# A change to a kernel

A Trainium2 kernel in raw Bass. Each change is traced through the code before it is run; then its result is given, and at the end why.

## The reference

~~~python
import numpy as np
import jax
import jax.numpy as jnp
def _softmax(x, axis=-1):
    return jax.nn.softmax(x, axis=axis)
def _gelu(x):
    return jax.nn.gelu(x, approximate=True)
def _silu(x):
    return jax.nn.silu(x)
def _sigmoid(x):
    return jax.nn.sigmoid(x)
def _layernorm(x, axis=-1, eps=1e-05):
    m = jnp.mean(x, axis=axis, keepdims=True)
    v = jnp.var(x, axis=axis, keepdims=True)
    return (x - m) / jnp.sqrt(v + eps)
def _scatter_add(tgt, idx, src, axis=0):
    return tgt.at[idx].add(src)
def _segment_sum(src, seg, n):
    return jax.ops.segment_sum(src, seg, n)
kernel_name = 'mk_seq_postln_d1_jaxref_r4_c0add1'
def setup_inputs(seed: int=0):
    np.random.seed(seed)
    _w = jnp.asarray
    def _L0_attn_setup():
        import jax, jax.numpy as jnp
        import numpy as np
        HIDDEN = 256
        STATE = 16
        BATCH = 4
        SEQ = 1024
        LN_EPS = 1e-05
        key = jax.random.key(seed)
        k_x, k_a, k_b, k_c, k_d = jax.random.split(key, 5)
        x = jax.random.normal(k_x, (BATCH, SEQ, HIDDEN), dtype=jnp.float32)
        A = jax.random.normal(k_a, (STATE, STATE), dtype=jnp.float32) * 0.1
        B = jax.random.normal(k_b, (STATE, HIDDEN), dtype=jnp.float32) * 0.1
        C = jax.random.normal(k_c, (HIDDEN, STATE), dtype=jnp.float32) * 0.1
        D = jax.random.normal(k_d, (HIDDEN, HIDDEN), dtype=jnp.float32) * 0.1
        gamma = jnp.ones((HIDDEN,), dtype=jnp.float32)
        beta = jnp.zeros((HIDDEN,), dtype=jnp.float32)
        return {'x': x, 'A': A, 'B': B, 'C': C, 'D': D, 'gamma': gamma, 'beta': beta}
    _L0_attn_in = _L0_attn_setup()
    def _L0_ffn_setup():
        import jax, jax.numpy as jnp
        import numpy as np
        BLOCK = 16
        _GRID = jnp.array([0.0, 0.5, 1.0, 1.5, 2.0, 3.0, 4.0, 6.0], dtype=jnp.float32)
        _MID = jnp.array([0.25, 0.75, 1.25, 1.75, 2.5, 3.5, 5.0], dtype=jnp.float32)
        def fp4_quant_dequant(x):
            shape = x.shape
            xb = x.reshape(shape[:-1] + (shape[-1] // BLOCK, BLOCK))
            scale = jnp.max(jnp.abs(xb), axis=-1, keepdims=True) / 6.0
            scale = jnp.maximum(scale, jnp.float32(1e-12))
            xn = xb / scale
            idx = jnp.searchsorted(_MID, jnp.abs(xn))
            q = _GRID[idx] * jnp.sign(xn) * scale
            return q.reshape(shape)
        def fp4_linear(x, w):
            xq = fp4_quant_dequant(x)
            wq = fp4_quant_dequant(w)
            return jnp.einsum('bsk,nk->bsn', xq, wq)
        key = jax.random.key(seed)
        k1, k2, k3, k4 = jax.random.split(key, 4)
        H, I = (256, 704)
        x = jax.random.normal(k1, (4, 1024, H), dtype=jnp.float32)
        w_gate = jax.random.normal(k2, (I, H), dtype=jnp.float32) * 0.02
        w_up = jax.random.normal(k3, (I, H), dtype=jnp.float32) * 0.02
        w_down = jax.random.normal(k4, (H, I), dtype=jnp.float32) * 0.02
        return {'x': x, 'w_gate': w_gate, 'w_up': w_up, 'w_down': w_down}
    _L0_ffn_in = _L0_ffn_setup()
    _d = {'L0_attn_x': _L0_attn_in['x'], 'L0_attn_A': _L0_attn_in['A'], 'L0_attn_B': _L0_attn_in['B'], 'L0_attn_C': _L0_attn_in['C'], 'L0_attn_D': _L0_attn_in['D'], 'L0_attn_gamma': _L0_attn_in['gamma'], 'L0_attn_beta': _L0_attn_in['beta'], 'L0_ffn_w_gate': _L0_ffn_in['w_gate'], 'L0_ffn_w_up': _L0_ffn_in['w_up'], 'L0_ffn_w_down': _L0_ffn_in['w_down']}
    _x0 = _d['L0_attn_x']
    _d['L0_attn_x'] = jax.random.normal(jax.random.fold_in(jax.random.key(seed), 1), (4, 2048, 256), dtype=_x0.dtype)
    del _x0
    return _d
def reference(L0_attn_x, L0_attn_A, L0_attn_B, L0_attn_C, L0_attn_D, L0_attn_gamma, L0_attn_beta, L0_ffn_w_gate, L0_ffn_w_up, L0_ffn_w_down):
    def _L0_attn_ref(x, A, B, C, D, gamma, beta):
        import jax, jax.numpy as jnp
        import numpy as np
        HIDDEN = 256
        STATE = 16
        BATCH = 4
        SEQ = 1024
        LN_EPS = 1e-05
        xB = jnp.einsum('bsh,nh->bsn', x, B)
        xD = jnp.einsum('bsh,oh->bso', x, D)
        def step(state, xb_t):
            state = state @ A.T + xb_t
            return (state, state)
        init = jnp.zeros((x.shape[0], A.shape[0]), dtype=x.dtype)
        _, states = jax.lax.scan(step, init, jnp.swapaxes(xB, 0, 1))
        states = jnp.swapaxes(states, 0, 1)
        out = jnp.einsum('bsn,hn->bsh', states, C) + xD
        mu = jnp.mean(out, axis=-1, keepdims=True)
        var = jnp.mean(jnp.square(out - mu), axis=-1, keepdims=True)
        out = (out - mu) * jax.lax.rsqrt(var + LN_EPS) * gamma + beta
        return out
    def _L0_ffn_ref(x, w_gate, w_up, w_down):
        import jax, jax.numpy as jnp
        import numpy as np
        BLOCK = 16
        _GRID = jnp.array([0.0, 0.5, 1.0, 1.5, 2.0, 3.0, 4.0, 6.0], dtype=jnp.float32)
        _MID = jnp.array([0.25, 0.75, 1.25, 1.75, 2.5, 3.5, 5.0], dtype=jnp.float32)
        def fp4_quant_dequant(x):
            shape = x.shape
            xb = x.reshape(shape[:-1] + (shape[-1] // BLOCK, BLOCK))
            scale = jnp.max(jnp.abs(xb), axis=-1, keepdims=True) / 6.0
            scale = jnp.maximum(scale, jnp.float32(1e-12))
            xn = xb / scale
            idx = jnp.searchsorted(_MID, jnp.abs(xn))
            q = _GRID[idx] * jnp.sign(xn) * scale
            return q.reshape(shape)
        def fp4_linear(x, w):
            xq = fp4_quant_dequant(x)
            wq = fp4_quant_dequant(w)
            return jnp.einsum('bsk,nk->bsn', xq, wq)
        gate = fp4_linear(x, w_gate)
        y = fp4_linear(x, w_up)
        h = jax.nn.silu(gate) * y
        return fp4_linear(h, w_down)
    x = L0_attn_x
    x = _layernorm(x + _L0_attn_ref(x, L0_attn_A, L0_attn_B, L0_attn_C, L0_attn_D, L0_attn_gamma, L0_attn_beta), axis=-1)
    x = _layernorm(x + _L0_ffn_ref(x, L0_ffn_w_gate, L0_ffn_w_up, L0_ffn_w_down), axis=-1)
    return x
_drawn_inputs = setup_inputs
def setup_inputs(seed=0):
    import zlib
    import numpy as np
    out = dict(_drawn_inputs(seed))
    spreads = {'L0_attn_gamma': (1.0, 0.2), 'L0_attn_beta': (0.0, 0.1)}
    factors = {}
    for name, (base, spread) in spreads.items():
        noise = np.random.default_rng([zlib.crc32(name.encode()), seed]).standard_normal(out[name].shape)
        drawn = base * np.exp(spread * noise) if base else spread * noise
        out[name] = jnp.asarray(drawn.astype(out[name].dtype))
    for name, factor in factors.items():
        out[name] = (out[name] * factor).astype(out[name].dtype)
    return out
~~~

## The kernel

This version passes the check below. Parts that the changes do not touch are left out, as marked.

~~~python
from contextlib import ExitStack
import concourse.bass as bass
from concourse import mybir
F32 = mybir.dt.float32
F32R = mybir.dt.float32r
ALU = mybir.AluOpType
ACT = mybir.ActivationFunctionType
# ... lines 8 to 13 stand in the diff
LEAST = 1.25 * MAGIC
MIN_SCALE = 1e-12
SIXTH = 1.0 / 6.0
SIXTH_UP = (1.0 + 2.0 ** -22) / 6.0
def ssm_fp4_ffn(nc, x, A, B, C, D, gamma, beta, w_gate, w_up, w_down, out):
    BATCH, SEQ, H = x.shape
    N = A.shape[0]
    FF = w_gate.shape[0]
    KH = H // P
    HALVES = BATCH * SEQ // (P * CHUNK)
# ... lines 24 to 30 stand in the diff
    FB = FF // BLOCK
    FH = FF // 2
    GU = 2 * FF
# ... lines 34 to 46 stand in the diff
            return ctx.enter_context(nc.sbuf_tensor(name, shape, dt))
        def bank(name):
            return ctx.enter_context(nc.psum_tensor(name, [P, 512], F32))
        def sem(name):
            return ctx.enter_context(nc.semaphore(name))
        ident = sb("ident", [P, P])
        neg_half = sb("neg_half", [P, 1])
        eps = sb("eps", [P, 1])
# ... lines 55 to 77 stand in the diff
        xRaw = scratch[:, 2 * W_COLS:].rearrange("p (b k) -> p b k", b=2)
        wAm = sb("wAm", [P, 3, W_COLS // BLOCK])
        used = [0]
        def view(width):
            at = used[0]
            used[0] += width
            assert used[0] <= 2 * W_COLS + 2 * CHUNK * H
            return scratch[:, at:at + width]
        hx = view(2 * FF).rearrange("p (b k) -> p b k", b=2)
# ... lines 87 to 91 left out
        x1p = view(RING * H).rearrange("p (b k) -> p b k", b=RING)
        xb = view(RING * H).rearrange("p (b k) -> p b k", b=RING)
        junk = view(H)
        xtHi = sb("xtHi", [P, 2, KH, P], F32R)
        xtLo = sb("xtLo", [P, 2, KH, P], F32R)
# ... lines 97 to 103 stand in the diff
        sum2 = sb("sum2", [P, CHUNK]); nm2t = sb("nm2t", [P, CHUNK]); ss2 = sb("ss2", [P, CHUNK])
        ve2t = sb("ve2t", [P, CHUNK]); rs2 = sb("rs2", [P, CHUNK])
        sum3 = sb("sum3", [P, CHUNK]); nm3t = sb("nm3t", [P, CHUNK]); ss3 = sb("ss3", [P, CHUNK])
        ve3t = sb("ve3t", [P, CHUNK]); rs3 = sb("rs3", [P, CHUNK])
        xAm = sb("xAm", [P, 4, HB]); xSc = sb("xSc", [P, 4, HB]); xRc = sb("xRc", [P, 4, HB])
        hAm = sb("hAm", [P, 4, FB]); hSc = sb("hSc", [P, 4, FB]); hRc = sb("hRc", [P, 4, FB])
        gate = [bank("gate0"), bank("gate1")]
        up = [bank("up0"), bank("up1")]
        yo = bank("yo")
        tx = bank("tx")
# ... lines 114 to 127 stand in the diff
        s_ldx = [sem(f"s_ldx{r}") for r in range(RING)]
        s_st = [sem(f"s_st{r}") for r in range(RING)]
        s_y = sem("s_y"); s_sq1 = sem("s_sq1"); s_ve1 = sem("s_ve1"); s_pow1 = sem("s_pow1")
        s_u = sem("s_u"); s_xb = sem("s_xb"); s_x1p = sem("s_x1p")
        s_nm2 = sem("s_nm2"); s_sq2 = sem("s_sq2"); s_ve2 = sem("s_ve2"); s_pow2 = sem("s_pow2")
        s_x1 = sem("s_x1"); s_amx = sem("s_amx"); s_xnx = sem("s_xnx"); s_mx = sem("s_mx")
        s_gx = sem("s_gx"); s_qx = sem("s_qx"); s_tx = sem("s_tx"); s_xhi = sem("s_xhi"); s_xlo = sem("s_xlo")
        s_gate = [sem("s_gate0"), sem("s_gate1")]; s_up = [sem("s_up0"), sem("s_up1")]
        s_silu = [sem("s_silu0"), sem("s_silu1")]; s_h = [sem("s_h0"), sem("s_h1")]
        s_amh = sem("s_amh"); s_xnh = sem("s_xnh"); s_mh = sem("s_mh"); s_gh = sem("s_gh"); s_qh = sem("s_qh")
        s_ta = sem("s_ta"); s_tb = sem("s_tb"); s_hia = sem("s_hia"); s_hib = sem("s_hib")
        s_loa = sem("s_loa"); s_lob = sem("s_lob"); s_dn = sem("s_dn")
        s_r = sem("s_r"); s_nm3 = sem("s_nm3"); s_sq3 = sem("s_sq3"); s_ve3 = sem("s_ve3")
        s_pow3 = sem("s_pow3"); s_out = sem("s_out")
        s_xam = sem("s_xam"); s_xsc = sem("s_xsc"); s_xsum = sem("s_xsum")
        s_ham = sem("s_ham"); s_hsc = sem("s_hsc"); s_hsum = sem("s_hsum")
        s_dve = sem("s_dve")
        s_act = sem("s_act")
# ... lines 146 to 169 left out
        def done_dma(h, m):
            return h * (16 * CHUNK // RING) + 16 * (m // RING + 1)
        def w_target(g, low):
            _, what, k, n = W_GROUPS[g]
            src = wbanks[g % 3]
            if what == "gu":
                dst = (wguLo if low else wguHi)[:, :, k * P:(k + n) * P].rearrange("p c (r k) -> p r c k", k=P)
                return dst, src[:, 0:n * KH * P].rearrange("p (r c k) -> p r c k", r=n, c=KH)
            w = wdLo if low else wdHi
            if what == "dA":
                return w[:, 0:KDA, k * P:(k + 1) * P], src[:, :].rearrange("p (c k) -> p c k", k=P)
# ... lines 181 to 186 stand in the diff
            with nc.allow_non_contiguous_dma("small operands"):
                sp.dma_start(aRaw[:, :], A).then_inc(s_small, 16)
                sp.dma_start(bRaw[:, :], B).then_inc(s_small, 16)
                sp.dma_start(cRaw[:, :, :], C.rearrange("(k p) n -> p k n", p=P)).then_inc(s_small, 16)
                sp.dma_start(dRaw[:, :, :], D.rearrange("(k p) d -> p k d", p=P)).then_inc(s_small, 16)
            def load_x(h):
                if h >= 2:
# ... lines 194 to 220 stand in the diff
                j, r = m % CHUNK, m % RING
                tile = h * CHUNK + m
                hh = h + m // CHUNK
                if not isinstance(tile, int) or tile >= RING:
                    sp.wait_ge(s_y, done(h, m - RING))
# ... lines 226 to 232 stand in the diff
                sp.wait_ge(s_out, done(h, m))
                sp.dma_start(out_v[h + m // CHUNK, :, j, :], outTile[:, r, :]).then_inc(s_st[r], 16)
            run(sp, [(load, 0), (store, 6 + RING - 1)])
            for r in range(RING):
                sp.wait_ge(s_st[r], 16 * TILES // RING)
# ... lines 238 to 251 stand in the diff
                pool.wait_ge(s_wam, k + 1)
                nc.gpsimd.tensor_tensor(blocks(wX[:, at:at + n]), blocks(wX[:, at:at + n]),
                                        each_block(wAm[:, 0, b0:b0 + nb], nb), ALU.mult).then_inc(s_wxn, 1)
            def w_scale(k):
                at, n = W_PIECES[k]
# ... lines 257 to 265 left out
            pool.wait_ge(s_bcast, 32)
            pool.wait_ge(s_wlo, len(W_GROUPS))
            def add_beta(h, m):
                r = m % RING
                pool.wait_ge(s_ldx[r], done_dma(h, m))
                nc.gpsimd.tensor_tensor(xb[:, r, :], xTile[:, r, :], beta_b[:, :], ALU.add).then_inc(s_xb, 1)
            def rstd(src, dst, ready, signal):
                def op(h, m):
                    j = m % CHUNK
                    pool.wait_ge(ready, done(h, m))
                    nc.gpsimd.tensor_tensor(dst[:, j:j + 1], src[:, j:j + 1], neg_half[:, :], ALU.pow).then_inc(signal, 1)
# ... lines 277 to 295 left out
            pow3 = rstd(ve3t, rs3, s_ve3, s_pow3)
            run(pool, [(h_norm, 4), (add_beta, 0), (pow1, 0), (x_norm, 1), (h_scale, 4), (x_scale, 1),
# ... lines 298 to 319 stand in the diff
            def xt_copy(u):
                h, t = u // 4, 2 * (u % 4)
                act.wait_ge(s_xt, u + 1)
                src = [yo, up[1]][u % 2][:, :].rearrange("p (t c k) -> p t c k", t=2, c=KH)
                nc.scalar.copy(xT[:, t:t + 2, :, h * P:(h + 1) * P], src).then_inc(s_xtc, 1)
            def w_abs(k):
                at, n = W_PIECES[k]
                act.wait_ge(s_wxn, k + 1)
                nc.scalar.activation(wM[:, at:at + n], wX[:, at:at + n], ACT.Abs, scale=MAGIC).then_inc(s_wm, 1)
            def w_hi(g):
# ... lines 330 to 347 stand in the diff
                act.wait_ge(s_y, done(h, m))
                nc.scalar.activation(junk, yo[:, 0:H], ACT.Square, scale=1.0 / 16.0,
                                     accum_out=ms1[:, j:j + 1]).then_inc(s_sq1, 1)
            def plus_eps(src, dst, scale, ready, signal):
                def op(h, m):
                    j = m % CHUNK
                    act.wait_ge(ready, done(h, m))
                    nc.scalar.activation(dst[:, j:j + 1], src[:, j:j + 1], ACT.Identity, bias=eps[:, :],
                                         scale=scale).then_inc(signal, 1)
                return op
            def neg_mean(src, dst, ready, signal):
                def op(h, m):
                    j = m % CHUNK
                    act.wait_ge(ready, done(h, m))
                    nc.scalar.mul(dst[:, j:j + 1], src[:, j:j + 1], -1.0 / H).then_inc(signal, 1)
                return op
            def spread(buf, ring, mean, dst, ready, signal):
                def op(h, m):
                    j = m % CHUNK
                    act.wait_ge(ready, done(h, m))
                    nc.scalar.activation(junk, buf[:, m % ring, :], ACT.Square, bias=mean[:, j:j + 1],
                                         accum_out=dst[:, j:j + 1]).then_inc(signal, 1)
# ... lines 370 to 373 left out
            def x_hi(h, m):
                act.wait_ge(s_tx, done(h, m))
                nc.scalar.copy(xtHi[:, m % 2, :, :].rearrange("p c k -> p (c k)"), tx[:, 0:H]).then_inc(s_xhi, 1)
# ... lines 377 to 385 left out
            def h_hi_a(h, m):
                act.wait_ge(s_ta, done(h, m))
                nc.scalar.copy(htHi[:, m % 2, 0:KDA, :].rearrange("p c k -> p (c k)"), ta[:, :]).then_inc(s_hia, 1)
            def h_hi_b(h, m):
                act.wait_ge(s_tb, done(h, m))
                nc.scalar.copy(htHi[0:96, m % 2, KDA:, :].rearrange("p c k -> p (c k)"),
                               tb[0:96, 0:2 * P]).then_inc(s_hib, 1)
# ... lines 393 to 403 left out
        def _(dve):
            def own(ins):
                dve_own[0] += 1
                ins.then_inc(s_dve, 1)
                dve.wait_ge(s_dve, dve_own[0])
            dve.wait_ge(s_dT, 1)
            own(nc.vector.tensor_reduce(csum[:, 0:KH], tx[:, :].rearrange("p (c k) -> p c k", c=KH), AX_X, ALU.add))
            own(nc.vector.tensor_scalar(csum[:, KH:2 * KH], csum[:, 0:KH], -1.0 / H, None, ALU.mult))
            for c in range(KH):
                ins = nc.vector.tensor_scalar(dT[:, c, :], tx[:, c * H:(c + 1) * H], csum[:, KH + c:KH + c + 1],
                                              None, ALU.add)
            ins.then_inc(s_dDone, 1)
# ... lines 416 to 426 stand in the diff
                nc.vector.reciprocal(am, up_).then_inc(s_wam, 1)
            def w_round(k):
                at, n = W_PIECES[k]
                wx, wm = wX[:, at:at + n], wM[:, at:at + n]
                dve.wait_ge(s_wm, k + 1)
                own(nc.vector.scalar_tensor_tensor(out=wx, in0=wm, scalar=LEAST, in1=wx, op0=ALU.max, op1=ALU.add))
                nc.vector.scalar_tensor_tensor(out=wm, in0=wm, scalar=LEAST, in1=wx, op0=ALU.max,
                                               op1=ALU.subtract, reverse1=True).then_inc(s_wg, 1)
            def w_lo(g):
                dve.wait_ge(s_whi, g + 1)
# ... lines 437 to 455 stand in the diff
                if k >= 1:
# ... lines 457 to 471 stand in the diff
                dve.wait_ge(s_pow1, done(h, m))
                nc.vector.scalar_tensor_tensor(out=x1p[:, r, :], in0=yo[:, 0:H], scalar=rs1[:, j:j + 1],
                                               in1=gamma_b[:, :], op0=ALU.mult, op1=ALU.mult).then_inc(s_u, 1)
            def add_x(h, m):
                j, r = m % CHUNK, m % RING
# ... lines 477 to 481 left out
            def norm2(h, m):
                j, r = m % CHUNK, m % RING
                dve.wait_ge(s_pow2, done(h, m))
                nc.vector.tensor_scalar(x1[:, j, :], x1p[:, r, :], nm2t[:, j:j + 1], rs2[:, j:j + 1],
                                        ALU.add, ALU.mult).then_inc(s_x1, 1)
# ... lines 487 to 496 left out
            def x_round(h, m):
                v, mg = xq[:, m % 2, :], xm[:, m % 2, :]
                dve.wait_ge(s_mx, done(h, m))
                nc.vector.scalar_tensor_tensor(out=v, in0=mg, scalar=LEAST, in1=v, op0=ALU.max,
                                               op1=ALU.add).then_inc(s_xsum, 1)
# ... lines 502 to 509 left out
            def times_up(a):
                def op(h, m):
                    cols = slice(a * FH, (a + 1) * FH)
# ... lines 513 to 541 left out
            def h_lo_b(h, m):
                dve.wait_ge(s_hib, done(h, m))
                nc.vector.tensor_tensor(htLo[0:96, m % 2, KDA:, :].rearrange("p c k -> p (c k)"), tb[0:96, 0:2 * P],
                                        as_f32(htHi[0:96, m % 2, KDA:, :]).rearrange("p c k -> p (c k)"),
                                        ALU.subtract).then_inc(s_lob, 1)
# ... lines 547 to 552 left out
            def norm3(h, m):
# ... lines 554 to 556 left out
                if not isinstance(tile, int) or tile >= RING:
                    dve.wait_ge(s_st[r], done_dma(h, m - RING))
                nc.vector.tensor_scalar(outTile[:, r, :], x1[:, j, :], nm3t[:, j:j + 1], rs3[:, j:j + 1],
                                        ALU.add, ALU.mult).then_inc(s_out, 1)
# ... lines 561 to 564 left out
        def _(pe):
            pe.wait_ge(s_small, 64)
            pe.wait_ge(s_const, 2)
            for c in range(KH):
                for k in range(KH):
                    ins = nc.tensor.transpose(tx[:, c * H + k * P:c * H + (k + 1) * P],
                                              dRaw[:, k, c * P:(c + 1) * P], ident[:, :])
            ins.then_inc(s_dT, 1)
            for k in range(KH):
                ins = nc.tensor.transpose(ta[0:N, k * P:(k + 1) * P], cRaw[:, k, :], ident[:, :])
            ins.then_inc(s_dT, 1)
            def pw(e):
# ... lines 577 to 596 stand in the diff
                                 start=True, stop=True).then_inc(s_g, 1)
            def x_transposes(u):
                h, t = u // 4, 2 * (u % 4)
                if t == 0:
                    pe.wait_ge(s_xload[h % 2], 16 * (h // 2 + 1))
                if u >= 2:
                    pe.wait_ge(s_xtc, u - 1)
                to = [yo, up[1]][u % 2]
                for q in range(2 * KH):
                    ins = nc.tensor.transpose(to[:, q * P:(q + 1) * P],
                                              xRaw[:, h % 2, (t * KH + q) * P:(t * KH + q + 1) * P], ident[:, :])
                ins.then_inc(s_xt, 1)
            def w_transposes(g):
                piece, what, k, n = W_GROUPS[g]
                pe.wait_ge(s_wq, piece + 1)
                if g >= 3:
                    pe.wait_ge(s_wlo, g - 2)
                to = wbanks[g % 3]
                if what == "gu":
                    for q in range(n * KH):
                        at = k * H + q * P
                        ins = nc.tensor.transpose(to[:, q * P:(q + 1) * P], wM[:, at:at + P], ident[:, :])
                else:
                    for q, (row, rows) in enumerate(KD[:KDA] if what == "dA" else KD[KDA:]):
# ... lines 621 to 675 stand in the diff
                if not isinstance(tile, int) or tile >= 1:
                    pe.wait_ge(s_xlo, done(h, m - 1))
                for c in range(KH):
                    ins = nc.tensor.transpose(tx[:, c * P:(c + 1) * P], xm[:, m % 2, c * P:(c + 1) * P], ident[:, :])
                ins.then_inc(s_tx, 1)
            def ffn_up(banks, weights_at, ready, signal, a):
                def op(h, m):
                    tile = h * CHUNK + m
                    cols = slice(weights_at + a * FH, weights_at + (a + 1) * FH)
# ... lines 685 to 687 left out
                    split_products(banks[a][:, 0:FH],
                                   [((xtHi[:, m % 2, c, :], xtLo[:, m % 2, c, :]),
                                     (wguHi[:, c, cols], wguLo[:, c, cols])) for c in range(KH)]).then_inc(signal[a], 1)
                return op
            def h_turn_a(h, m):
# ... lines 693 to 696 left out
                for q, (row, rows) in enumerate(KD[:KDA]):
                    ins = nc.tensor.transpose(ta[0:rows, q * P:(q + 1) * P], hm[:, m % 2, row:row + rows], ident[:, :])
                ins.then_inc(s_ta, 1)
            def h_turn_b(h, m):
# ... lines 701 to 704 left out
                for q, (row, rows) in enumerate(KD[KDA:]):
                    ins = nc.tensor.transpose(tb[0:rows, q * P:(q + 1) * P], hm[:, m % 2, row:row + rows], ident[:, :])
# ... lines 707 to 744 left out
~~~

## The check

Each version is built for the chip and then run in the instruction-level simulator with its race detector on. The run must end, and the outputs must be finite and agree with the reference within bounds. A version can fail by a data race, a semaphore race, a deadlock, NaN or inf, wrong values, a read of memory that it has not written, or a refusal by the build. The simulator fills memory that was never written with NaN and refuses most reads of bytes that still belong to an earlier tile.

## Change 1, to the kernel above

~~~diff
--- before.py
+++ after.py
@@ -8,6 +8,7 @@
 AX_X = mybir.AxisListType.X
 P = 128
 CHUNK = 8
+SUPER = 8
 BLOCK = 16
 LN_EPS = 1e-5
 MAGIC = float(2 ** 22)
@@ -24,7 +25,12 @@
     TILES = HALVES * CHUNK
     CHUNKS = BATCH * SEQ // CHUNK
     CPB = SEQ // CHUNK
-    ROUNDS = CPB.bit_length() - 1
+    SPB = CPB // SUPER
+    SUPERS = BATCH * SPB
+    ROUNDS = SPB.bit_length() - 1
+    LOG_C = CHUNK.bit_length() - 1
+    LOG_S = SUPER.bit_length() - 1
+    SQUARES = LOG_C + LOG_S + ROUNDS
     PAIRS = CHUNKS // 512
     BPP = BATCH // PAIRS
     HB = H // BLOCK
@@ -34,13 +40,17 @@
     KD = [(0, 128), (128, 128), (256, 128), (384, 128), (512, 96), (608, 96)]
     KDA = 4
     NKD = len(KD)
-    assert CHUNK * N == P and H == 2 * P and FF == 704 and PAIRS == 2 and 2 * GU // P == 22
+    assert CHUNK * N == P and SUPER == CHUNK and SUPERS == P and H == 2 * P and FF == 704 and PAIRS == 2 and 2 * GU // P == 22
     WG_ROWS = GU // P
     W_COLS = WG_ROWS * H + KH * FF
     W_PIECES = [(0, 3 * H), (3 * H, 3 * H), (6 * H, 3 * H), (9 * H, 2 * H),
                 (WG_ROWS * H, FF), (WG_ROWS * H + FF, FF)]
     W_GROUPS = [(0, "gu", 0, 2), (1, "gu", 2, 2), (1, "gu", 4, 2), (2, "gu", 6, 2), (2, "gu", 8, 1),
                 (3, "gu", 9, 2), (4, "dA", 0, 0), (4, "dB", 0, 0), (5, "dA", 1, 0), (5, "dB", 1, 0)]
+    STATES_AFTER = {4 * KH * b + 4 * KH + 1: b for b in range(BATCH - 1)}
+    GROUPS_FROM = max(STATES_AFTER)
+    LAST_AFTER = {u + 2: b for u, b in STATES_AFTER.items()}
+    ABS_AFTER = {9: (0, 1, 2), 13: (3,), 17: (4, 5)}
     RING = 4
     with ExitStack() as ctx:
         def sb(name, shape, dt=F32):
@@ -55,23 +65,27 @@
         gamma_b = sb("gamma_b", [P, H])
         beta_b = sb("beta_b", [P, H])
         dT = sb("dT", [P, KH, H])
-        cPad = sb("cPad", [P, CHUNK, H])
+        cStack = sb("cStack", [3 * N, H], F32R)
         wguHi = sb("wguHi", [P, KH, GU], F32R)
         wguLo = sb("wguLo", [P, KH, GU], F32R)
         wdHi = sb("wdHi", [P, NKD, H], F32R)
         wdLo = sb("wdLo", [P, NKD, H], F32R)
         xT = sb("xT", [P, CHUNK, KH, CHUNKS])
-        states = sb("states", [P, CHUNKS])
+        statesHi = sb("statesHi", [P, CHUNKS], F32R)
+        statesLo = sb("statesLo", [P, CHUNKS], F32R)
         dRaw = sb("dRaw", [P, KH, H])
         cRaw = sb("cRaw", [P, KH, N])
         aRaw = sb("aRaw", [N, N])
         bRaw = sb("bRaw", [N, H])
-        cT = sb("cT", [N, H])
         csum = sb("csum", [P, 4])
-        power = sb("power", [N, 2 * (3 + ROUNDS), N])
+        power = sb("power", [N, 2 * SQUARES, N])
         qRev = sb("qRev", [N, CHUNK + 1, N])
         gPad = sb("gPad", [P, KH, 2 * P - N])
-        carry = sb("carry", [N, BATCH, CPB + 1])
+        sRev = sb("sRev", [N, 2 * SUPER, N])
+        fLast = sb("fLast", [N, CHUNKS])
+        eLast = sb("eLast", [N, SUPERS])
+        carry = sb("carry", [N, BATCH, SPB + 1])
+        enter = sb("enter", [P, SUPERS])
         scratch = sb("scratch", [P, 2 * W_COLS + 2 * CHUNK * H])
         wX = scratch[:, 0:W_COLS]
         wM = scratch[:, W_COLS:2 * W_COLS]
@@ -97,7 +111,10 @@
         htHi = sb("htHi", [P, 2, NKD, P], F32R)
         htLo = sb("htLo", [P, 2, NKD, P], F32R)
         xtTile = sb("xtTile", [P, RING, KH, P])
-        stTile = sb("stTile", [P, RING, P])
+        stTile = sb("stTile", [3 * N, RING, P], F32R)
+        qPad = xtTile[:, :, :, :].rearrange("p b c k -> p (b c) k")
+        cHi = xtHi[0:N, 0, :, :].rearrange("p c k -> p (c k)")
+        cLo = xtLo[0:N, 0, :, :].rearrange("p c k -> p (c k)")
         xTile = view(RING * H).rearrange("p (b k) -> p b k", b=RING)
         outTile = view(RING * H).rearrange("p (b k) -> p b k", b=RING)
         ms1 = sb("ms1", [P, CHUNK]); ve1t = sb("ve1t", [P, CHUNK]); rs1 = sb("rs1", [P, CHUNK])
@@ -114,14 +131,16 @@
         ta = bank("ta")
         tb = bank("tb")
         wbanks = [ta, tb, tx]
-        s_small = sem("s_small"); s_bcast = sem("s_bcast"); s_wload = sem("s_wload")
+        s_small = sem("s_small"); s_bcast = sem("s_bcast")
+        s_wload = [sem(f"s_wload{q}") for q in range(4)]
         s_xload = [sem("s_xload0"), sem("s_xload1")]
-        s_const = sem("s_const"); s_cpad0 = sem("s_cpad0"); s_cpad = sem("s_cpad")
-        s_dT = sem("s_dT"); s_dSum = sem("s_dSum"); s_dDone = sem("s_dDone")
+        s_const = sem("s_const"); s_qpad0 = sem("s_qpad0"); s_qpad = sem("s_qpad"); s_cstack = sem("s_cstack")
+        s_dT = sem("s_dT"); s_dDone = sem("s_dDone")
         s_pw = sem("s_pw"); s_pwc = sem("s_pwc"); s_g = sem("s_g"); s_gc = sem("s_gc")
         s_xt = sem("s_xt"); s_xtc = sem("s_xtc")
-        s_loc = sem("s_loc"); s_locc = sem("s_locc"); s_rnd = sem("s_rnd"); s_rndc = sem("s_rndc")
-        s_in = sem("s_in"); s_states = sem("s_states")
+        s_loc = sem("s_loc"); s_last = sem("s_last"); s_ent0 = sem("s_ent0"); s_elast = sem("s_elast")
+        s_rnd = sem("s_rnd"); s_rndc = sem("s_rndc"); s_ent = sem("s_ent"); s_entc = sem("s_entc")
+        s_st_ps = sem("s_st_ps"); s_sthi = sem("s_sthi"); s_states = sem("s_states")
         s_wam = sem("s_wam"); s_wxn = sem("s_wxn"); s_wm = sem("s_wm"); s_wg = sem("s_wg")
         s_wq = sem("s_wq"); s_wt = sem("s_wt"); s_whi = sem("s_whi"); s_wlo = sem("s_wlo")
         s_ld = [sem(f"s_ld{r}") for r in range(RING)]
@@ -181,6 +200,10 @@
             return w[0:96, KDA:, k * P:(k + 1) * P], src[0:96, 0:2 * P].rearrange("p (c k) -> p c k", k=P)
         def as_f32(ap):
             return ap.bitcast(F32)
+        def last_chunks(c):
+            return fLast[:, :].rearrange("p (b s c) -> p b s c", b=BATCH, c=SUPER)[:, :, :, c]
+        def to_sup(ap):
+            return ap.rearrange("p (b s) -> p b s", b=BATCH)
         block = ctx.enter_context(nc.Block())
         @block.sync
         def _(sp):
@@ -194,27 +217,38 @@
                     sp.wait_ge(s_xt, 4 * (h - 1))
                 sp.dma_start(xRaw[:, h % 2, :], x_v[h].rearrange("p t d -> p (t d)")).then_inc(s_xload[h % 2], 16)
             load_x(0)
+            load_x(1)
             wg = wX[:, 0:WG_ROWS * H].rearrange("p (r k) -> p r k", k=H)
             full = FF // P
             part = FF - full * P
-            sp.dma_start(wg[:, 0:full, :], w_gate[0:full * P, :].rearrange("(r p) k -> p r k", p=P)).then_inc(s_wload, 16)
-            sp.dma_start(wg[0:part, full, :], w_gate[full * P:FF, :]).then_inc(s_wload, 16)
-            sp.dma_start(wg[part:P, full, :], w_up[0:P - part, :]).then_inc(s_wload, 16)
-            load_x(1)
+            rows3 = W_PIECES[0][1] // H
+            def gate_rows(a, b):
+                return w_gate[a * P:b * P, :].rearrange("(r p) k -> p r k", p=P)
+            sp.dma_start(wg[:, 0:rows3, :], gate_rows(0, rows3)).then_inc(s_wload[0], 16)
+            sp.dma_start(wg[:, rows3:full, :], gate_rows(rows3, full)).then_inc(s_wload[1], 16)
+            sp.dma_start(wg[0:part, full, :], w_gate[full * P:FF, :]).then_inc(s_wload[1], 16)
+            sp.dma_start(wg[part:P, full, :], w_up[0:P - part, :]).then_inc(s_wload[1], 16)
+            load_x(2)
             sp.dma_start(wg[:, full + 1:WG_ROWS, :],
-                         w_up[P - part:FF, :].rearrange("(r p) k -> p r k", p=P)).then_inc(s_wload, 16)
+                         w_up[P - part:FF, :].rearrange("(r p) k -> p r k", p=P)).then_inc(s_wload[2], 16)
+            load_x(3)
             sp.dma_start(wX[:, WG_ROWS * H:].rearrange("p (r k) -> p r k", k=FF),
-                         w_down.rearrange("(r p) k -> p r k", p=P)).then_inc(s_wload, 16)
+                         w_down.rearrange("(r p) k -> p r k", p=P)).then_inc(s_wload[3], 16)
             sp.dma_start(gamma_b[:, :], gamma.unsqueeze(0).to_broadcast([P, H])).then_inc(s_bcast, 16)
             sp.dma_start(beta_b[:, :], beta.unsqueeze(0).to_broadcast([P, H])).then_inc(s_bcast, 16)
-            sp.wait_ge(s_cpad0, 1)
             sp.wait_ge(s_dDone, 2)
-            for t in range(CHUNK):
-                r = CHUNK - 1 - t
-                sp.dma_start(cPad[N * r:N * r + N, t, :], cT[:, :]).then_inc(s_cpad, 16)
-            for h in range(2, HALVES):
+            for q, part_ in enumerate((cHi, cLo, cHi)):
+                sp.dma_start(as_f32(cStack[N * q:N * q + N, :]), as_f32(part_)).then_inc(s_cstack, 16)
+            sp.wait_ge(s_qpad0, 1)
+            sp.wait_ge(s_gc, KH)
+            for c in range(SUPER):
+                r = SUPER - 1 - c
+                sp.dma_start(qPad[N * r:N * r + N, c, :],
+                             qRev[:, 0:CHUNK, :].rearrange("p a n -> p (a n)")).then_inc(s_qpad, 16)
+            for h in range(4, HALVES):
                 load_x(h)
             sp.wait_ge(s_states, PAIRS)
+            sp.wait_ge(s_sthi, PAIRS)
             sp.wait_ge(s_xtc, 4 * HALVES)
             sp.wait_ge(s_wlo, len(W_GROUPS))
             def load(h, m):
@@ -226,7 +260,9 @@
                     sp.wait_ge(s_xb, done(h, m - RING))
                 cols = bass.ds(hh * P, P)
                 sp.dma_start(xtTile[:, r, :, :], xT[:, j, :, cols]).then_inc(s_ld[r], 16)
-                sp.dma_start(stTile[:, r, :], states[:, cols]).then_inc(s_ld[r], 16)
+                rows = slice(N * (CHUNK - 1 - j), N * (CHUNK - j))
+                for q, part_ in enumerate((statesHi, statesHi, statesLo)):
+                    sp.dma_start(as_f32(stTile[N * q:N * q + N, r, :]), as_f32(part_[rows, cols])).then_inc(s_ld[r], 16)
                 sp.dma_start(xTile[:, r, :], x_v[hh, :, j, :]).then_inc(s_ldx[r], 16)
             def store(h, m):
                 j, r = m % CHUNK, m % RING
@@ -238,14 +274,15 @@
         @block.gpsimd
         def _(pool):
             nc.gpsimd.memset(ident[:, :], 0.0).then_inc(s_const, 1)
-            nc.gpsimd.memset(cPad[:, :, :], 0.0).then_inc(s_cpad0, 1)
             nc.gpsimd.memset(neg_half[:, :], -0.5)
             nc.gpsimd.memset(eps[:, :], LN_EPS)
             nc.gpsimd.memset(gPad[:, :, P:], 0.0)
             nc.gpsimd.memset(carry[:, :, 0:1], 0.0)
+            nc.gpsimd.memset(sRev[:, SUPER + 1:, :], 0.0)
             pool.wait_ge(s_const, 1)
             nc.gpsimd.affine_select(out=ident[:, :], in_=ident[:, :], compare_op=ALU.not_equal, fill=1.0,
                                     base=0, pattern=[[-1, P]], channel_multiplier=1).then_inc(s_const, 1)
+            nc.gpsimd.memset(qPad, 0.0).then_inc(s_qpad0, 1)
             def w_norm(k):
                 at, n = W_PIECES[k]
                 b0, nb = at // BLOCK, n // BLOCK
@@ -298,22 +335,28 @@
                        (pow2, 0), (pow3, 6)])
         @block.scalar
         def _(act):
-            def power_copy(k, dst, cols, signal=s_pwc):
+            def power_copy(k, dst, cols):
                 act.wait_ge(s_pw, k)
-                nc.scalar.copy(dst, yo[0:N, cols[0]:cols[1]].rearrange("p (a n) -> p a n", n=N)).then_inc(signal, 1)
+                nc.scalar.copy(dst, up[0][0:N, cols[0]:cols[1]].rearrange("p (a n) -> p a n", n=N)).then_inc(s_pwc, 1)
+            def powers(e):
+                if e == 0:
+                    power_copy(1, power[:, 1:2, :], (0, N))
+                    power_copy(1, qRev[:, CHUNK - 1:CHUNK, :], (0, N))
+                    return
+                power_copy(e + 1, power[:, 2 * e:2 * e + 2, :], (0, 2 * N))
+                if e == LOG_C:
+                    power_copy(e + 1, sRev[:, SUPER - 1:SUPER, :], (N, 2 * N))
+                if e <= LOG_C + LOG_S:
+                    rev, e0 = (qRev, e) if e <= LOG_C else (sRev, e - LOG_C)
+                    n_new = 2 ** (e0 - 1)
+                    power_copy(e + 1, rev[:, CHUNK - 2 ** e0:CHUNK - n_new, :], (2 * N, (2 + n_new) * N))
             act.wait_ge(s_small, 64)
             act.wait_ge(s_const, 2)
             nc.scalar.copy(power[:, 0, :], aRaw[:, :]).then_inc(s_pwc, 1)
             nc.scalar.copy(qRev[:, CHUNK, :], ident[0:N, 0:N]).then_inc(s_pwc, 1)
-            power_copy(1, power[:, 1:2, :], (0, N))
-            nc.scalar.copy(qRev[:, 7:8, :], yo[0:N, 0:N].rearrange("p (a n) -> p a n", n=N)).then_inc(s_pwc, 1)
-            for e in range(1, 4):
-                n_new = 2 ** (e - 1)
-                power_copy(e + 1, power[:, 2 * e:2 * e + 2, :], (0, 2 * N))
-                j0 = CHUNK - 2 ** e
-                power_copy(e + 1, qRev[:, j0:j0 + n_new, :], (2 * N, (2 + n_new) * N))
-            for e in range(4, 3 + ROUNDS):
-                power_copy(e + 1, power[:, 2 * e:2 * e + 2, :], (0, 2 * N))
+            nc.scalar.copy(sRev[:, SUPER, :], ident[0:N, 0:N]).then_inc(s_pwc, 1)
+            for e in range(LOG_C + 1):
+                powers(e)
             for c in range(KH):
                 act.wait_ge(s_g, c + 1)
                 nc.scalar.copy(gPad[:, c, 0:P], gate[c][:, 0:P]).then_inc(s_gc, 1)
@@ -330,18 +373,28 @@
                 act.wait_ge(s_wt, g + 1)
                 dst, src = w_target(g, 0)
                 nc.scalar.copy(dst, src).then_inc(s_whi, 1)
-            wk, wg_ = 0, 0
+            def last_states(b):
+                act.wait_ge(s_loc, b + 1)
+                cols = slice(b % BPP * CPB, (b % BPP + 1) * CPB)
+                nc.scalar.copy(fLast[:, b * CPB:(b + 1) * CPB], gate[b // BPP][0:N, cols]).then_inc(s_last, 1)
             for u in range(4 * HALVES):
                 xt_copy(u)
-                if u % 3 == 2 and wk < len(W_PIECES):
-                    w_abs(wk)
-                    wk += 1
-            while wk < len(W_PIECES):
-                w_abs(wk)
-                wk += 1
-            while wg_ < len(W_GROUPS):
-                w_hi(wg_)
-                wg_ += 1
+                if LOG_C + 1 + u < SQUARES:
+                    powers(LOG_C + 1 + u)
+                for k in ABS_AFTER.get(u, ()):
+                    w_abs(k)
+                if u in LAST_AFTER:
+                    last_states(LAST_AFTER[u])
+                if u >= GROUPS_FROM:
+                    w_hi(u - GROUPS_FROM)
+            for g in range(4 * HALVES - GROUPS_FROM, len(W_GROUPS)):
+                w_hi(g)
+            last_states(BATCH - 1)
+            act.wait_ge(s_ent0, 1)
+            nc.scalar.copy(eLast[:, :], up[0][0:N, 0:SUPERS]).then_inc(s_elast, 1)
+            for p in range(PAIRS):
+                act.wait_ge(s_st_ps, p + 1)
+                nc.scalar.copy(statesHi[:, p * 512:(p + 1) * 512], gate[p][:, :]).then_inc(s_sthi, 1)
             act.wait_ge(s_wlo, len(W_GROUPS))
             def mean_square(h, m):
                 j = m % CHUNK
@@ -416,11 +469,16 @@
             dve.wait_ge(s_dT, 2)
             own(nc.vector.tensor_reduce(csum[0:N, 0:1], ta[0:N, 0:H], AX_X, ALU.add))
             own(nc.vector.tensor_scalar(csum[0:N, 1:2], csum[0:N, 0:1], -1.0 / H, None, ALU.mult))
-            nc.vector.tensor_scalar(cT[:, :], ta[0:N, 0:H], csum[0:N, 1:2], None, ALU.add).then_inc(s_dDone, 1)
+            own(nc.vector.tensor_scalar(cHi, ta[0:N, 0:H], csum[0:N, 1:2], None, ALU.add))
+            nc.vector.scalar_tensor_tensor(out=cLo, in0=ta[0:N, 0:H], scalar=csum[0:N, 1:2], in1=as_f32(cHi),
+                                           op0=ALU.add, op1=ALU.subtract).then_inc(s_dDone, 1)
             def w_scales(k):
                 at, n = W_PIECES[k]
                 b0, nb = at // BLOCK, n // BLOCK
                 am, sc, up_ = (wAm[:, q, b0:b0 + nb] for q in range(3))
+                for q, (first, count) in enumerate(((0, 1), (1, 3), (2, 1), (4, 1))):
+                    if k == first:
+                        dve.wait_ge(s_wload[q], 16 * count)
                 own(nc.vector.tensor_reduce(am, blocks(wX[:, at:at + n]), AX_X, ALU.max, apply_absolute_value=True))
                 nc.vector.tensor_scalar(sc, am, SIXTH, MIN_SCALE, ALU.mult, ALU.max)
                 own(nc.vector.tensor_scalar(up_, am, SIXTH_UP, MIN_SCALE, ALU.mult, ALU.max))
@@ -437,19 +495,17 @@
                 hi, _ = w_target(g, 0)
                 dst, src = w_target(g, 1)
                 nc.vector.tensor_tensor(dst, src, as_f32(hi), ALU.subtract).then_inc(s_wlo, 1)
-            def local(p):
-                dve.wait_ge(s_loc, p + 1)
-                nc.vector.tensor_copy(states[:, p * 512:(p + 1) * 512], gate[p][:, :])
-                nc.vector.tensor_copy(carry[:, p * BPP:(p + 1) * BPP, 1:],
-                                      gate[p][0:N, :].rearrange("p (b c) -> p b c", b=BPP)).then_inc(s_locc, 1)
-            def doubling(k, p):
+            def add_within():
+                dve.wait_ge(s_rnd, 1)
+                dve.wait_ge(s_last, BATCH)
+                nc.vector.tensor_tensor(carry[:, :, 1:], to_sup(up[0][0:N, P:2 * P]), last_chunks(SUPER - 1),
+                                        ALU.add).then_inc(s_rndc, 1)
+            def doubling(k):
                 d = 2 ** k
-                dve.wait_ge(s_rnd, k * PAIRS + p + 1)
-                cur = carry[:, p * BPP:(p + 1) * BPP, 1 + d:]
-                add = up[0] if p == 0 else tb
-                nc.vector.tensor_tensor(cur, cur, add[0:N, :].rearrange("p (b c) -> p b c", b=BPP)[:, :, 0:CPB - d],
+                dve.wait_ge(s_rnd, k + 2)
+                cur = carry[:, :, 1 + d:]
+                nc.vector.tensor_tensor(cur, cur, to_sup(up[0][0:N, P:2 * P])[:, :, 0:SPB - d],
                                         ALU.add).then_inc(s_rndc, 1)
-            dve.wait_ge(s_wload, 80)
             for k in range(len(W_PIECES) + 1):
                 if k < len(W_PIECES):
                     w_scales(k)
@@ -457,15 +513,16 @@
                     w_round(k - 1)
             for g in range(len(W_GROUPS)):
                 w_lo(g)
+            add_within()
+            for k in range(ROUNDS):
+                doubling(k)
+            dve.wait_ge(s_ent, 1)
+            nc.vector.tensor_copy(enter[:, :], up[0][:, 0:SUPERS]).then_inc(s_entc, 1)
             for p in range(PAIRS):
-                local(p)
-            for k in range(ROUNDS):
-                for p in range(PAIRS):
-                    doubling(k, p)
-            for p in range(PAIRS):
-                dve.wait_ge(s_in, p + 1)
-                st = states[:, p * 512:(p + 1) * 512]
-                nc.vector.tensor_tensor(st, st, gate[p][:, :], ALU.add).then_inc(s_states, 1)
+                dve.wait_ge(s_sthi, p + 1)
+                cols = slice(p * 512, (p + 1) * 512)
+                nc.vector.tensor_tensor(statesLo[:, cols], gate[p][:, :], as_f32(statesHi[:, cols]),
+                                        ALU.subtract).then_inc(s_states, 1)
             dve.wait_ge(s_bcast, 32)
             def scale_gamma(h, m):
                 j, r = m % CHUNK, m % RING
@@ -577,20 +634,29 @@
                 return power[:, 2 * e, :]
             def pwT(e):
                 return power[:, 2 * e + 1, :]
-            nc.tensor.transpose(yo[0:N, 0:N], aRaw[:, :], ident[0:N, 0:N]).then_inc(s_pw, 1)
-            pe.wait_ge(s_pwc, 4)
-            copies = 4
-            for e in range(1, 3 + ROUNDS):
-                nc.tensor.matmul(yo[0:N, 0:N], pwT(e - 1), pw(e - 1), start=True, stop=True)
-                ins = nc.tensor.matmul(yo[0:N, N:2 * N], pw(e - 1), pwT(e - 1), start=True, stop=True)
-                if e <= 3:
-                    n_new = 2 ** (e - 1)
-                    ins = nc.tensor.matmul(yo[0:N, 2 * N:(2 + n_new) * N], pw(e - 1),
-                                           qRev[:, CHUNK - n_new:CHUNK, :].rearrange("p a n -> p (a n)"),
+            copies = [3]
+            def powers(e):
+                pe.wait_ge(s_pwc, copies[0])
+                if e == 0:
+                    nc.tensor.transpose(up[0][0:N, 0:N], aRaw[:, :], ident[0:N, 0:N]).then_inc(s_pw, 1)
+                    copies[0] += 2
+                    return
+                nc.tensor.matmul(up[0][0:N, 0:N], pwT(e - 1), pw(e - 1), start=True, stop=True)
+                ins = nc.tensor.matmul(up[0][0:N, N:2 * N], pw(e - 1), pwT(e - 1), start=True, stop=True)
+                copies[0] += 1
+                if e == LOG_C:
+                    copies[0] += 1
+                if e <= LOG_C + LOG_S:
+                    rev, e0 = (qRev, e) if e <= LOG_C else (sRev, e - LOG_C)
+                    n_new = 2 ** (e0 - 1)
+                    ins = nc.tensor.matmul(up[0][0:N, 2 * N:(2 + n_new) * N], pw(e - 1),
+                                           rev[:, CHUNK - n_new:CHUNK, :].rearrange("p a n -> p (a n)"),
                                            start=True, stop=True)
+                    copies[0] += 1
                 ins.then_inc(s_pw, 1)
-                copies += 2 if e <= 3 else 1
-                pe.wait_ge(s_pwc, copies)
+            for e in range(LOG_C + 1):
+                powers(e)
+            pe.wait_ge(s_pwc, copies[0])
             for c in range(KH):
                 nc.tensor.matmul(gate[c][:, 0:P], bRaw[:, c * P:(c + 1) * P],
                                  qRev[:, 1:CHUNK + 1, :].rearrange("p a n -> p (a n)"),
@@ -621,55 +687,75 @@
                         at = WG_ROWS * H + k * FF + row
                         ins = nc.tensor.transpose(to[0:rows, q * P:(q + 1) * P], wM[:, at:at + rows], ident[:, :])
                 ins.then_inc(s_wt, 1)
-            def chunk_states(p):
+            def chunk_states(b):
+                if b == 0:
+                    pe.wait_ge(s_gc, KH)
+                pe.wait_ge(s_xtc, 4 * KH * (b + 1))
                 for t in range(CHUNK):
                     for c in range(KH):
-                        ins = nc.tensor.matmul(gate[p][:, :], gPad[:, c, N * t:N * t + P],
-                                               xT[:, t, c, p * 512:(p + 1) * 512],
-                                               start=(t == 0 and c == 0), stop=(t == CHUNK - 1 and c == KH - 1))
+                        ins = nc.tensor.matmul(gate[b // BPP][:, b % BPP * CPB:(b % BPP + 1) * CPB],
+                                               gPad[:, c, N * t:N * t + P], xT[:, t, c, b * CPB:(b + 1) * CPB],
+                                               start=(t == 0 and c == 0), stop=(t == CHUNK - 1 and c == KH - 1),
+                                               skip_group_check=True)
                 ins.then_inc(s_loc, 1)
-            for u in range(2 * HALVES):
+            def flat(ap):
+                return ap.rearrange("p a n -> p (a n)")
+            for u in range(4 * HALVES):
                 x_transposes(u)
-            pe.wait_ge(s_gc, KH)
-            pe.wait_ge(s_xtc, 2 * HALVES)
-            chunk_states(0)
-            for u in range(2 * HALVES, 4 * HALVES):
-                x_transposes(u)
-            pe.wait_ge(s_xtc, 4 * HALVES)
-            chunk_states(1)
-            pe.wait_ge(s_dDone, 2)
-            for g in range(len(W_GROUPS)):
+                if LOG_C + 1 + u < SQUARES:
+                    powers(LOG_C + 1 + u)
+                if u in STATES_AFTER:
+                    chunk_states(STATES_AFTER[u])
+                if u == GROUPS_FROM:
+                    pe.wait_ge(s_dDone, 2)
+                if u >= GROUPS_FROM:
+                    w_transposes(u - GROUPS_FROM)
+            for g in range(4 * HALVES - GROUPS_FROM, len(W_GROUPS)):
                 w_transposes(g)
+            chunk_states(BATCH - 1)
+            pe.wait_ge(s_last, BATCH)
+            pe.wait_ge(s_pwc, copies[0])
+            for c in range(SUPER - 1):
+                ins = nc.tensor.matmul(up[0][:, 0:SUPERS], flat(sRev[:, 2 + c:2 + c + SUPER, :]), last_chunks(c),
+                                       start=(c == 0), stop=(c == SUPER - 2), skip_group_check=True)
+            ins.then_inc(s_ent0, 1)
+            pe.wait_ge(s_elast, 1)
+            nc.tensor.matmul(up[0][0:N, P:2 * P], pwT(LOG_C), eLast[:, :], start=True, stop=True,
+                             skip_group_check=True).then_inc(s_rnd, 1)
+            for k in range(ROUNDS):
+                pe.wait_ge(s_rndc, k + 1)
+                nc.tensor.matmul(up[0][0:N, P:2 * P], pwT(LOG_C + LOG_S + k), carry[:, :, 1:], start=True, stop=True,
+                                 skip_group_check=True).then_inc(s_rnd, 1)
+            pe.wait_ge(s_rndc, ROUNDS + 1)
+            nc.tensor.matmul(up[0][:, 0:SUPERS], flat(sRev[:, 1:1 + SUPER, :]), carry[:, :, 0:SPB], start=False,
+                             stop=True, skip_group_check=True).then_inc(s_ent, 1)
+            pe.wait_ge(s_entc, 1)
+            pe.wait_ge(s_qpad, 16 * SUPER)
+            for p in range(PAIRS):
+                cols = gate[p][:, :].rearrange("p (s c) -> p s c", c=SUPER)
+                for c in range(SUPER):
+                    ins = nc.tensor.matmul(cols[:, :, c], qPad[:, c, :], enter[:, p * SUPERS // PAIRS:(p + 1) * SUPERS // PAIRS],
+                                           start=False, stop=True, skip_group_check=True)
+                ins.then_inc(s_st_ps, 1)
+            pe.wait_ge(s_states, PAIRS)
             pe.wait_ge(s_wlo, len(W_GROUPS))
-            pe.wait_ge(s_locc, PAIRS)
-            for k in range(ROUNDS):
-                for p in range(PAIRS):
-                    if k >= 1:
-                        pe.wait_ge(s_rndc, (k - 1) * PAIRS + p + 1)
-                    nc.tensor.matmul((up[0] if p == 0 else tb)[0:N, :], pwT(3 + k),
-                                     carry[:, p * BPP:(p + 1) * BPP, 1:], start=True, stop=True).then_inc(s_rnd, 1)
-            for p in range(PAIRS):
-                pe.wait_ge(s_rndc, (ROUNDS - 1) * PAIRS + p + 1)
-                nc.tensor.matmul(gate[p][:, :], qRev[:, 0:CHUNK, :].rearrange("p a n -> p (a n)"),
-                                 carry[:, p * BPP:(p + 1) * BPP, 0:CPB], start=True, stop=True).then_inc(s_in, 1)
-            pe.wait_ge(s_states, PAIRS)
-            pe.wait_ge(s_cpad, 16 * CHUNK)
+            pe.wait_ge(s_cstack, 48)
             def split_products(to, terms):
                 passes = [(l, r) for (lh, ll), (rh, rl) in terms for l, r in ((lh, rh), (lh, rl), (ll, rh))]
                 for q, (l, r) in enumerate(passes):
                     ins = nc.tensor.matmul(to, l, r, start=(q == 0), stop=(q == len(passes) - 1))
                 return ins
             def layer(h, m):
-                j, r = m % CHUNK, m % RING
+                r = m % RING
                 tile = h * CHUNK + m
-                pe.wait_ge(s_ld[r], 2 * done_dma(h, m))
+                pe.wait_ge(s_ld[r], 4 * done_dma(h, m))
                 if not isinstance(tile, int) or tile >= 6:
                     pe.wait_ge(s_r, done(h, m - 6))
                 elif tile >= 1:
                     pe.wait_ge(s_u, done(h, m - 1))
                 for c in range(KH):
                     nc.tensor.matmul(yo[:, 0:H], xtTile[:, r, c, :], dT[:, c, :], start=(c == 0), stop=False)
-                nc.tensor.matmul(yo[:, 0:H], stTile[:, r, :], cPad[:, j, :], start=False, stop=True).then_inc(s_y, 1)
+                nc.tensor.matmul(yo[:, 0:H], stTile[:, r, :], cStack[:, :], start=False, stop=True).then_inc(s_y, 1)
             def x_turn(h, m):
                 tile = h * CHUNK + m
                 pe.wait_ge(s_qx, done(h, m))
~~~

### Trace

1. The hunks in diff order.
 - Constants: `SUPER`, `SPB`, `SUPERS`, `SQUARES`, and the schedule tables `STATES_AFTER`, `LAST_AFTER`, `ABS_AFTER`.
 - Buffers: `cPad`, `cT` and `states` go; `cStack`, `statesHi/Lo`, `sRev`, `fLast`, `eLast`, `enter` and a smaller `carry` come. `qPad` aliases `xtTile`; `cHi`/`cLo` alias `xtHi`/`xtLo`.
 - Semaphores: four `s_wload`, plus `s_qpad*`, `s_cstack`, `s_last`, `s_ent*`, `s_elast`, `s_st_ps`, `s_sthi`.
 - Sync: split weight loads, `cStack` and `qPad` DMAs, four loads per tile on `s_ld`.
 - Pool: memsets of `sRev` and `qPad`.
 - Scalar: `powers`, `last_states`, `eLast` and `statesHi` copies.
 - Vector: `cHi`/`cLo`, per-piece load waits, `add_within`, `doubling`, `enter`, `statesLo`.
 - Tensor: powers move to `up[0]`; chunk states per batch; two-level scan in `up[0]`; correction added into `gate[p]`; `layer` uses `cStack`.

2. Constants. There are 8192 rows, so CHUNKS = 1024, HALVES = 8, CPB = 256, SPB = 32, SUPERS = 128, ROUNDS = 5, SQUARES = 11, PAIRS = 2 and BPP = 2. `STATES_AFTER` is {9:0, 17:1, 25:2}, `GROUPS_FROM` is 25, and `LAST_AFTER` is {11:0, 19:1, 27:2}. Space per partition: about 13 KiB leaves (`cPad` 8, `states` 4, `cT` 1) and 3.5 KiB comes off `carry`; about 16 KiB arrives (`cStack` 1, `statesHi/Lo` 8, `sRev` 1, `fLast` 4, small ones 1). No growth.

3. Do the power copies count alike on both engines? Three initial copies give `copies = [3]`. e=0 adds 2, e=1 and 2 add 2 each, e=3 adds 3 (the pair, `sRev[7]`, `qRev[0:4]`), e=4..6 add 2, e=7..10 add 1. Scalar issues the same numbers. `sRev[7]` takes columns N:2N at e=3, (A^8)^T; e=4..6 fill `sRev` slots 6, 4:6 and 0:4. The counts agree.

4. Can the interleaved loop deadlock? `load_x(2)` needs `s_xt` 4 and `load_x(3)` needs 8, both reachable from the first two halves. Scalar at u=9 needs pieces 0..2, whose loads follow at latest `load_x(2)`; `w_round(0)` needs only the first `w_abs`. Pieces 4 and 5 come at u=17, after `load_x(3)`. `load_x(4)` waits for `s_dDone` 2, `s_gc` 2, the Pool memset and `s_xt` 12, none dependent on u=16. `last_states(0)` at Scalar u=11 needs `s_loc` 1, issued by TensorE after u=9 with `s_xtc` 8. No cycle appears.

5. Do the aliases race? `qPad` is zeroed, then DMAs wait on `s_qpad0`, and TensorE waits `s_qpad` 128 before reading. `load` overwrites `xtTile` only after `s_states` 2 and `s_sthi` 2, which follow the last `qPad` matmul. `cHi`/`cLo` are read by the `cStack` DMAs after `s_dDone` 2, and `layer` waits `s_cstack` 48 before tile work can reach `xtHi`. Closed.

6. Does the tile read match? `load` adds one `xtTile` and three `stTile` DMAs, 64 per tile on `s_ld[r]`, and `layer` waits `4 * done_dma`. Rows `N*(7-j)` are the position j slots; Hi·cHi + Hi·cLo + Lo·cHi is the split product. That agrees.

7. Bank access: does `last_states(0)` read `gate[0]` while `chunk_states(1)` writes it? The latter waits `s_xtc` 16, which comes from `xt_copy(15)`, behind `last_states(0)` on Scalar's FIFO queue. After `chunk_states(3)`, `pe.wait_ge(s_last, BATCH)` precedes more writes. The final reads of `gate[p]` follow `s_st_ps`, then `s_sthi`. Closed.

8. Does the correction really add to the local states? Its lines are `nc.tensor.matmul(cols[:, :, c], qPad[:, c, :], ..., start=False, stop=True, skip_group_check=True)`, so the result depends on the written-bits of `gate[p]`. The previous writers are `chunk_states(b)` into `gate[b // BPP][:, b % BPP * CPB:...]`, with `start=(t == 0 and c == 0)`.
 - For b=0: `gate[0]` columns 0:256, start at t=0, c=0, then fifteen accumulations. Its bits are set.
 - For b=1: same bank, columns 256:512, and its first matmul again has start=True. The Trainium skill's PSUM page states that such a matmul clears the bits, not the data, of the whole 2 KiB bank on the quadrants it writes. The output has 128 partitions, so all four quadrants lose the bits of columns 0:256; b=1's later matmuls set only 256:512.
 - `gate[1]` gets the same from b=2 and b=3.

 No later matmul touches the bank before the correction. For p=0, c=0, columns 0, 8, ..., 504 are addressed: those below 256 have the bit clear and are overwritten, those from 256 add. After c=7 every column of batch 0 holds only the entering-state term; batch 2 likewise in `gate[1]`.

9. Could `last_states` save the local part? It copies only partitions 0:16 into `fLast`, used for the scan, so the data reaching `statesHi` and `statesLo` is still the overwritten bank. `skip_group_check=True` changes no bit.

10. The same question for `up[0]`. The seven `sRev` matmuls build columns 0:128 on 128 partitions, started at c=0. Then six matmuls with start=True write `up[0][0:N, P:2 * P]` (one plus five rounds), each clearing quadrant 0 over the whole bank. The last one, `up[0][:, 0:SUPERS]` with `start=False`, therefore overwrites partitions 0..31 and adds on 32..127. The entering states of in-super positions 7 and 6 lose their within-super sum. A second fault of the same kind.

11. Size of the loss. For batches 0 and 2 the states lack their own chunk's inputs. With B and C near 0.1 and 256 inputs, an `xB` entry is around 1.6, so the missing C-term is around 0.6 against an `xD` of about 1.6. That is far beyond rounding, yet all values stay finite: the overwritten words hold real products, and `rstd` still sees positive variances.

12. Weighing. Waits, counts and aliases close. The clearing is fixed by TensorE's program order, so it happens on every schedule, and no semaphore or race is involved. Nothing printed resets the bits or re-adds the local states. The forecast is finite but wrong outputs, chiefly for batches 0 and 2; the remaining doubt is in the builder's handling of the new float32r DMA and operand forms.

Verdict before the run: it gives wrong values (chance of passing: 9 in 100).

### Result

The version gave wrong values.

~~~text
output 0 (4, 2048, 256): relative error 2.028e-01 (under 2e-2 is asked for); farthest at (2, 749, 109): 1.2579725980758667 for -0.7670381665229797
~~~

## Trying a fix

Steps 8 and 10 found it. Output 0's farthest element, (2, 749, 109), is in batch 2, whose written-bits in `gate[1]` batch 3's start clears. Row 749 is position 5 of its super-chunk, so step 10's fault spares its entering state; both are mended.

~~~diff
--- before.py
+++ after.py
@@ -499,5 +499,5 @@
                 dve.wait_ge(s_rnd, 1)
                 dve.wait_ge(s_last, BATCH)
-                nc.vector.tensor_tensor(carry[:, :, 1:], to_sup(up[0][0:N, P:2 * P]), last_chunks(SUPER - 1),
+                nc.vector.tensor_tensor(carry[:, :, 1:], to_sup(up[1][0:N, P:2 * P]), last_chunks(SUPER - 1),
                                         ALU.add).then_inc(s_rndc, 1)
             def doubling(k):
@@ -505,5 +505,5 @@
                 dve.wait_ge(s_rnd, k + 2)
                 cur = carry[:, :, 1 + d:]
-                nc.vector.tensor_tensor(cur, cur, to_sup(up[0][0:N, P:2 * P])[:, :, 0:SPB - d],
+                nc.vector.tensor_tensor(cur, cur, to_sup(up[1][0:N, P:2 * P])[:, :, 0:SPB - d],
                                         ALU.add).then_inc(s_rndc, 1)
             for k in range(len(W_PIECES) + 1):
@@ -696,5 +696,5 @@
                         ins = nc.tensor.matmul(gate[b // BPP][:, b % BPP * CPB:(b % BPP + 1) * CPB],
                                                gPad[:, c, N * t:N * t + P], xT[:, t, c, b * CPB:(b + 1) * CPB],
-                                               start=(t == 0 and c == 0), stop=(t == CHUNK - 1 and c == KH - 1),
+                                               start=(b % BPP == 0 and t == 0 and c == 0), stop=(t == CHUNK - 1 and c == KH - 1),
                                                skip_group_check=True)
                 ins.then_inc(s_loc, 1)
@@ -721,9 +721,9 @@
             ins.then_inc(s_ent0, 1)
             pe.wait_ge(s_elast, 1)
-            nc.tensor.matmul(up[0][0:N, P:2 * P], pwT(LOG_C), eLast[:, :], start=True, stop=True,
+            nc.tensor.matmul(up[1][0:N, P:2 * P], pwT(LOG_C), eLast[:, :], start=True, stop=True,
                              skip_group_check=True).then_inc(s_rnd, 1)
             for k in range(ROUNDS):
                 pe.wait_ge(s_rndc, k + 1)
-                nc.tensor.matmul(up[0][0:N, P:2 * P], pwT(LOG_C + LOG_S + k), carry[:, :, 1:], start=True, stop=True,
+                nc.tensor.matmul(up[1][0:N, P:2 * P], pwT(LOG_C + LOG_S + k), carry[:, :, 1:], start=True, stop=True,
                                  skip_group_check=True).then_inc(s_rnd, 1)
             pe.wait_ge(s_rndc, ROUNDS + 1)
~~~

The first batch's start clears each gate bank once; the second batch overwrites its still-clear columns, then accumulates, so both keep their bits for the correction. The scan rounds move to `up[1]`, which is free because `chunk_states(3)` waits for `s_xtc` 32, and `s_rndc` 6 covers its last read. Semaphore counts and space stay unchanged. The powers and window indices recount correctly, so the remaining risk is a fault in lines left out. Chance of passing: 91 in 100.

The patched version passed the check.

The pass confirms the two mends together; neither was run alone, and the patched version was not run on a chip. The patch cures both faults and keeps the two-level scan and TensorE's add, with no wait added. `yo` would serve as well as `up[1]`: after `s_xtc` 32 it too lies idle until `layer`. Placing row 749 in chunk 93, in-super position 5, takes eight consecutive rows per chunk, which is likely, as `x_v` is left out.

## Why change 1 failed

The rule that decides both faults comes from the Trainium skill's PSUM page: a matmul with the start flag clears the written-bits, not the data, over the whole 2 KiB bank on the quadrants it writes, and a later matmul without the flag overwrites wherever the bit is clear.

Before the change nothing relied on bits that a second group could clear. One group with one start filled all 512 columns of `gate[p]`, and VectorE copied it to `states` and added the correction there. The doubling products were likewise added to `carry` by VectorE.

The page gives the rule as measured on silicon, so a chip would give wrong sums too, without an error (not run).

The trace in hindsight. Steps 8 and 10 decided it.

Step 2 has one wrong sum, "about 16 KiB arrives": its own items give 1 + 8 + 1 + 4 + 1 = 15 KiB, against about 16.5 KiB leaving, so the space still shrinks.

The result shows that the failing version built and ran to its end, which settles step 12's doubt about whether the float32r forms build and step 4's question of deadlock. The pass of the patched version bears out the split product of step 6 within the check's bounds.

To carry over. When a change packs two accumulation groups into one PSUM bank and later adds with `start=False`, list every start matmul in that bank by quadrant, in issue order, and check that none comes, on the same quadrant, between data and a matmul that is still to add to it.
